# A change to a kernel

A Trainium2 kernel in Tile for eight cores. Each change is traced through the code before it is run; then its result is given, and at the end why.

## The inputs

From the reference program:

~~~python
kernel_name = 'mk_recurrent_d2_jaxref_r4_3d0aa8'
~~~

The reference program's inputs, by name, type and shape, before any split over the cores:

~~~text
L0_attn_x: bfloat16 [4, 2048, 256]
L0_attn_Ws: bfloat16 [16, 256]
L0_attn_bs: bfloat16 [16]
L0_attn_Wi: bfloat16 [16, 256]
L0_attn_bi: bfloat16 [16]
L0_attn_Wo: bfloat16 [256, 16]
L0_attn_bo: bfloat16 [256]
L0_attn_Wg: bfloat16 [256, 256]
L0_attn_bg: bfloat16 [256]
L0_attn_ln_w: bfloat16 [256]
L0_attn_ln_b: bfloat16 [256]
L0_attn_A: bfloat16 [16, 16]
L0_ffn_Win: bfloat16 [256, 64]
L0_ffn_bin_: bfloat16 [64]
L0_ffn_W1: bfloat16 [64, 16]
L0_ffn_b1: bfloat16 [64, 16]
L0_ffn_W2: bfloat16 [64, 16]
L0_ffn_b2: bfloat16 [64]
L0_ffn_Wout: bfloat16 [64, 256]
L0_ffn_bout: bfloat16 [256]
L1_attn_Wq: bfloat16 [256, 256]
L1_attn_bq: bfloat16 [256]
L1_attn_Wk: bfloat16 [256, 256]
L1_attn_bk: bfloat16 [256]
L1_attn_Wv: bfloat16 [256, 256]
L1_attn_bv: bfloat16 [256]
L1_ffn_wg: bfloat16 [256, 8]
L1_ffn_w1: bfloat16 [8, 256, 1024]
L1_ffn_b1: bfloat16 [8, 1024]
L1_ffn_w2: bfloat16 [8, 1024, 256]
L1_ffn_b2: bfloat16 [8, 256]
~~~

## The kernel

This version passes the check below. Parts that the changes do not touch are left out, as marked.

~~~python
import numpy as np
import concourse.bass as bass
import concourse.tile as tile
from concourse import mybir
from concourse.replica_groups import get_cc_xor_peer_info
BF = mybir.dt.bfloat16
F16 = mybir.dt.float16
F32 = mybir.dt.float32
U16 = mybir.dt.uint16
U32 = mybir.dt.uint32
I32 = mybir.dt.int32
ALU = mybir.AluOpType
ACT = mybir.ActivationFunctionType
AX = mybir.AxisListType
G8 = [list(range(8))]
EPS = 1e-5
W = 16
NC_ = 128 + W
CAP = 384
NH = CAP // 128
def input_shard_spec():
    return {}
def _bf(a):
    import ml_dtypes
    return np.ascontiguousarray(a.astype(ml_dtypes.bfloat16))
def _const_bf():
    p = np.arange(128)[:, None]
    m = np.arange(128)[None, :]
    return _bf(np.concatenate([p == m, p < m, np.broadcast_to(m, (128, 128)), p // 16 == np.arange(8)[None, :]], 1).astype(np.float32))
def _const_sel():
    p = np.arange(128)[:, None, None]
    q = np.arange(8)[None, :, None]
    m = np.arange(128)[None, None, :]
    return np.ascontiguousarray((p == 16 * q + m % 16).astype(np.float16).reshape(128, 1024))
def _pid_table():
    t = np.zeros((8, 128, 41), np.float32)
    p = np.arange(128)
    for c in range(8):
        t[c, :, 0] = 1.0
        if c == 0:
            t[c, :64, 0] = 0.0
        t[c, :, 1:9] = (np.arange(8) < c)[None, :]
        t[c, :, 9:17] = (p[:, None] // 16 == np.arange(8)[None, :])
        t[c, :, 33:41] = (p[:, None] // 8 == np.arange(8)[None, :])
        t[c, :, 17:33] = np.arange(16)[None, :] * 128 + p[:, None] + 1
    return t.reshape(8, 128 * 41)
def kernel(tc, ins, outs):
    nc = tc.nc
    V, S, P, T = nc.vector, nc.scalar, nc.gpsimd, nc.tensor
    x, out = ins["L0_attn_x"], outs[0]
    cst_d = nc.inline_tensor(_const_bf(), name="cst_tab")
    sel_d = nc.inline_tensor(_const_sel(), name="sel_tab")
    pid_d = nc.inline_tensor(_pid_table(), name="pid_tab")
    from contextlib import ExitStack
    es = ExitStack()
    with es:
        sb = es.enter_context(tc.sbuf_pool(name="sb", bufs=1))
        wk = es.enter_context(tc.sbuf_pool(name="wk", bufs=2))
        ps = es.enter_context(tc.psum_pool(name="ps", bufs=1))
        dr = es.enter_context(tc.tile_pool(name="dr", bufs=1, space=bass.MemoryType.DRAM))
        def mm_ps(shape=(128, 512), dt=F32):
            return ps.tile(list(shape), dt, tag="mm", bufs=4, name="mmps")
        def tp_ps(shape=(128, 512), dt=F32):
            return ps.tile(list(shape), dt, tag="tp", bufs=2, name="tpps")
        def rn_ps(shape=(128, 512), dt=F32):
            return ps.tile(list(shape), dt, tag="rn", bufs=2, name="rnps")
        def sbt(name, shape, dt=BF, tag=None):
            return sb.tile(list(shape), dt, name=name, tag=tag or name)
        pid = nc.sync.partition_id()
        xw = sbt("xw", [128, 9, 256], tag="X")
        xwin = x[:, bass.ds(pid * 256, 256), :].rearrange("b (h p) d -> h p b d", p=128)
        prev = (pid + 7) % 8
        nc.sync.dma_start(out=xw[:, 4:8, :], in_=xwin[1])
        cst = sbt("cst", [128, 392])
        nc.scalar.dma_start(out=cst[:], in_=cst_d[:, :])
        wg_n = sbt("wg_n", [128, 2, 256])
        nc.scalar.dma_start(out=wg_n[:], in_=ins["L0_attn_Wg"].rearrange("(m p) d -> p m d", p=128))
        wsi_n = sbt("wsi_n", [16, 2, 256])
        nc.scalar.dma_start(out=wsi_n[:, 0, :], in_=ins["L0_attn_Ws"][:, :])
        nc.scalar.dma_start(out=wsi_n[:, 1, :], in_=ins["L0_attn_Wi"][:, :])
        nc.sync.dma_start(out=xw[0:64, 8, :], in_=x[:, bass.ds(prev * 256 + 240, 16), :])
        nc.sync.dma_start(out=xw[64:128, 8, :], in_=x[:, bass.ds(pid * 256 + 112, 16), :])
        nc.sync.dma_start(out=xw[:, 0:4, :], in_=xwin[0])
        ptab = sbt("ptab", [128, 41], F32)
        nc.sync.dma_start(out=ptab[:], in_=pid_d[bass.ds(pid, 1), :].rearrange("o (p c) -> (o p) c", p=128))
        def load(name, shape, src, eng=None):
            t = sbt(name, shape)
            (eng or nc.sync).dma_start(out=t[:], in_=src)
            return t
        def twice(v):
            return v[:, :].unsqueeze(0).to_broadcast([2] + list(v.shape))
        def row(v):
            return v.rearrange("(o d) -> o d", o=1)
# ... lines 94 to 131 left out
        b2_n = load("b2_n", [8, 256], ins["L1_ffn_b2"][:, :])
        w1 = sbt("w1", [128, 8, 2, 1024])
        w2 = sbt("w2", [128, 8, 8, 256])
# ... lines 135 to 139 left out
        def l0(*dims):
            n = int(np.prod(dims))
            a = L0[:, l0off[0]:l0off[0] + n]
            l0off[0] += n
            names = "abcd"[:len(dims)]
            if len(dims) == 1:
                return a
            return a.rearrange("p (%s) -> p %s" % (" ".join(names), " ".join(names)), **{c: d for c, d in zip(names[1:], dims[1:])})
# ... lines 148 to 150 left out
        ga = l0(8, 256)
        wom = l0(8, 256)
        dg = l0(16, 128)
        wup = l0(2, 1152)
        ident = cst[:, 0:128]
        tri = cst[:, 128:256]
        iota = cst[:, 256:384]
        iota16 = sbt("iota16", [128, 64], F16)
        P.tensor_copy(iota16[:], iota[:, 0:64])
        hsel = cst[:, 384:392]
        mask8 = ptab[:, 9:17]
        maskt = ptab[0:64, 33:41]
        valr = ptab[:, 17:33]
        onesb = sbt("onesb", [128, 128])
        V.memset(onesb[:], 1.0)
        ones1 = onesb[0:1, :]
        V.memset(wup[:, 0, :], 0.0)
        V.memset(wup[:, 1, :], 0.0)
        powt = sbt("powt", [128, 8], F32)
        V.memset(powt[:], -0.5)
        st = sbt("st", [128, 9, 6], F32)
        mv = sbt("mv", [128, 9, 2], F32)
        va = sbt("va", [128, 2, 9], F32)
# ... lines 174 to 176 left out
        def norm0(a, b):
            for t in range(a, b):
                V.bn_stats(st[:, t, :], xw[:, t, :])
                V.bn_aggr(mv[:, t, :], st[:, t, :])
            V.tensor_scalar(va[:, 0, a:b], mv[:, a:b, 1], EPS, None, op0=ALU.add)
            V.scalar_tensor_tensor(va[:, 1, a:b], va[:, 0, a:b], EPS, mv[:, a:b, 1], op0=ALU.mult, op1=ALU.add)
            S.activation(sd[:, :, a:b], va[:, :, a:b], ACT.Sqrt)
            V.reciprocal(rr[:, :, a:b], sd[:, :, a:b])
            for t in range(a, b):
                V.tensor_scalar(xn2[:, t, :], xw[:, t, :], mv[:, t, 0:1], rr[:, 1, t:t + 1], op0=ALU.subtract, op1=ALU.mult)
        S.activation(sd[:, 0, 0:8], onesb[:, 0:8], ACT.Sqrt)
        ffnf = sbt("ffnf", [128, 50], F32)
        P.tensor_copy(ffnf[:, 32:48], ffn_n[:, 32:48])
        negb1 = sbt("negb1", [128, 16], F32)
        for h in range(16):
            P.tensor_scalar(dg[:, h, :], ident, ffnf[:, 32 + h:33 + h], None, op0=ALU.mult)
        norm0(4, 9)
        norm0(0, 4)
        jk1 = sbt("jk1", [128, 1], F32)
        S.activation(jk1[:], sd[:, 0, 0:1], ACT.Sigmoid)
        V.tensor_tensor(cc_[:], sd[:, 1, :], rr[:, 0, :], op=ALU.mult)
        lnf = sbt("lnf", [128, 2, 2], F32)
        V.tensor_copy(lnf[:], lnwb[:])
        wsi_s = sbt("wsi_s", [16, 256])
        P.tensor_tensor(wsi_s[:], wsi_n[:, 0, :], wsi_n[:, 1, :], op=ALU.add)
        pt = tp_ps((128, 2, 256), BF)
        for k in range(2):
            for m in range(2):
                T.transpose(pt[:, k, m * 128:(m + 1) * 128], wg_n[:, m, k * 128:(k + 1) * 128], ident)
        pt2 = rn_ps((128, 2, 16), BF)
        for k in range(2):
            T.transpose(pt2[:, k, :], wsi_s[:, k * 128:(k + 1) * 128], ident[0:16, 0:16])
        wgT = sbt("wgT", [128, 2, 256])
        wuT = sbt("wuT", [128, 2, 8, 16])
        for k in range(2):
            S.activation(wcat[:, k, 0:256], pt[:, k, :], ACT.Copy, scale=lnf[:, 0, k:k + 1])
        S.activation(wgT[:], pt[:], ACT.Copy)
        for k in range(2):
            V.tensor_scalar(wup[:, k, :].rearrange("p (g s) -> p g s", s=144)[:, :, 0:16], pt2[:, k, :].unsqueeze(1).to_broadcast([128, 8, 16]),
                            lnf[:, 0, k:k + 1], None, op0=ALU.mult)
        V.tensor_copy(wuT[:], pt2[:].unsqueeze(2).to_broadcast([128, 2, 8, 16]))
        bsr = sbt("bsr", [1, 8, 16])
        V.tensor_tensor(bsr[:], bsi[:, 0, :].unsqueeze(1).to_broadcast([1, 8, 16]), bsi[:, 1, :].unsqueeze(1).to_broadcast([1, 8, 16]), op=ALU.add)
        pbu = rn_ps((128, 1), F32)
        T.matmul(pbu[:], bsr[:].rearrange("p g n -> p (g n)"), onesb[0:1, 0:1], start=True, stop=False)
        for k in range(2):
            T.matmul(pbu[:], wuT[:, k].rearrange("p g n -> p (g n)"), lnwb[:, 1, k:k + 1], start=False, stop=(k == 1))
# ... lines 224 to 236 left out
        def trans(ts):
            pt = tp_ps((128, 2, 2, 128), BF)
            for j, t in enumerate(ts):
                for k in range(2):
                    T.transpose(pt[:, j, k, :], xn2[:, t, k * 128:(k + 1) * 128], ident)
            S.activation(xT[:, ts[0]:ts[0] + len(ts)], pt[:, 0:len(ts)], ACT.Copy)
# ... lines 243 to 252 left out
        U = sbt("U", [128, NC_])
# ... lines 254 to 259 left out
        def sweep(it):
            hp, hn = Hb[(it + 1) % 2], Hb[it % 2]
            pr = rn_ps((128, NC_))
            T.matmul(pr[:], ident, U[:], start=True, stop=False)
            T.matmul(pr[:], abdT[:], hp[:, 0:NC_], start=False, stop=True)
            S.activation(hn[:, 1:NC_ + 1], pr[:], ACT.Tanh)
        sw = [1]
        def sweeps(n):
            for _ in range(n):
                if sw[0] < W:
                    sweep(sw[0])
                    sw[0] += 1
# ... lines 272 to 275 left out
        c2 = sbt("c2", [128, 1], F32)
# ... lines 277 to 279 left out
        s_tm = sbt("s_tm", [128, 8, 64])
        psT = tp_ps((128, 4, 128), BF)
        for t in range(8):
            pm = mm_ps((128, 320))
            for k in range(2):
                T.matmul(pm[:], xT[:, t, k, :], wcat[:, k, :], start=(k == 0), stop=False, skip_group_check=True)
            T.matmul(pm[:, 0:256], ones1, brow[:], start=False, stop=True, skip_group_check=True)
            V.tensor_scalar(s_tm[:, t, :], pm[:, 256:320], cc_[:, t:t + 1], None, op0=ALU.mult)
            S.activation(ga[:, t, :], pm[:, 0:256], ACT.Sigmoid)
            if t % 2:
                j = t // 2
                T.transpose(psT[:, j, :], s_tm[:, 2 * j:2 * j + 2, :].rearrange("p a m -> p (a m)"), ident)
            sweeps(1)
        sT = sbt("sT", [128, 512])
        V.tensor_scalar(sT[:], psT[:].rearrange("p a b -> p (a b)"), ffnf[:, 48:49], None, op0=ALU.add)
        pG = mm_ps()
        for h in range(16):
            hh = wk.tile([128, 512], BF, name="hh", bufs=3)
            V.tensor_scalar(hh[:], sT[:], ffnf[:, h:h + 1], negb1[:, h:h + 1], op0=ALU.mult, op1=ALU.max)
            T.matmul(pG[:], dg[:, h, :], hh[:], start=(h == 0), stop=(h == 15))
            if h % 2:
                sweeps(1)
        sweeps(W)
        wo_r = sbt("wo_r", [128, 2, 8, 16])
        V.tensor_copy(wo_r[:], wo_n[:].unsqueeze(2).to_broadcast([128, 2, 8, 16]))
        pw = tp_ps((128, 2, 128), BF)
        for m in range(2):
            T.transpose(pw[:, m, :], wo_r[:, m].rearrange("p g n -> p (g n)"), ident)
# ... lines 308 to 311 left out
        H = Hb[(W - 1) % 2]
        wqkT = sbt("wqkT", [128, 3, 2, 256])
        for i in range(3):
            pt = tp_ps((128, 2, 256), BF)
            for k in range(2):
                for m in range(2):
                    T.transpose(pt[:, k, m * 128:(m + 1) * 128], wqkv_n[:, i, m, k * 128:(k + 1) * 128], ident)
            S.activation(wqkT[:, i], pt[:], ACT.Copy)
        b12T = sbt("b12T", [128, 64], F32)
        pt = tp_ps((128, 64), BF)
        T.transpose(pt[:], b1_n[:], ident[0:64, 0:64])
        V.tensor_copy(b12T[:], pt[:])
        bqkf = sbt("bqkf", [128, 2, 2], F32)
        V.tensor_scalar(bqkf[:, 0, :], bqk[:, 0, :], 0.25, None, op0=ALU.mult)
        V.tensor_copy(bqkf[:, 1, :], bqk[:, 1, :])
        gT = sbt("gT", [128, 4, 128])
        V.tensor_scalar(gT[:].rearrange("p a b -> p (a b)"), pG[:], c2[:], None, op0=ALU.add)
        for t in range(8):
            V.tensor_scalar(xn[:, t, :], xw[:, t, :], mv[:, t, 0:1], rr[:, 0, t:t + 1], op0=ALU.subtract, op1=ALU.mult)
        sc = sbt("sc", [128, 2, 4, 4, 16], F32)
        P.memset(sc[:], -1e30)
        fl = lambda a: a.rearrange("p a d -> p (a d)")
        x1 = sbt("x1", [128, 8, 256])
        st2 = sbt("st2", [128, 8, 6], F32)
        mv2 = sbt("mv2", [128, 8, 2], F32)
        rr2 = sbt("rr2", [128, 8], F32)
        y1n = sbt("y1n", [128, 8, 256], tag="A")
        xpkf = sbt("xpkf", [128, 1024], F32)
        xpk = xpkf[:].bitcast(BF).rearrange("p (c k) -> p c k", k=2)
        v = sbt("v", [128, 8, 256], tag="V")
        aw = sbt("aw", [128, 2, 4, 4, 16])
        am = sbt("am", [128, 2, 4, 16], F32)
        s1 = sbt("s1", [128, 8, 256], tag="S")
        pS2 = rn_ps((128, 2, 4, 4, 16))
        def att_v(q):
            pm = mm_ps()
            for j in range(2):
                t = 2 * q + j
                for k in range(2):
                    T.matmul(pm[:, 256 * j:256 * j + 256], xpk[:, 128 * t:128 * t + 128, k], wqkT[:, 2, k, :], start=(j == 0 and k == 0), stop=False, skip_group_check=True)
            T.matmul(pm[:], ones1, rep[:, 2].rearrange("p a d -> p (a d)"), start=False, stop=True, skip_group_check=True)
            S.activation(fl(v[:, 2 * q:2 * q + 2]), pm[:], ACT.Copy)
        def att_qk(i, m, c):
            pm = mm_ps()
            for k in range(2):
                T.matmul(pm[:], wqkT[:, i, k, 128 * m:128 * m + 128], xpk[:, 512 * c:512 * c + 512, k], start=(k == 0), stop=(k == 1))
            S.activation(qkT[:, i, m, 512 * c:512 * c + 512], pm[:], ACT.Identity, bias=bqkf[:, i, m:m + 1], scale=0.25 if i == 0 else 1.0)
        pL = rn_ps((128, 8, 8))
        mx = sbt("mx", [128, 8, 8], F32)
        mi = sbt("mi", [128, 8, 8], U32)
# ... lines 362 to 364 left out
        for q in range(4):
            qq = slice(2 * q, 2 * q + 2)
            pf = mm_ps()
            T.matmul(pf[:], ones1, rep[:, 1].rearrange("p a d -> p (a d)"), start=True, stop=False)
            T.matmul(pf[:], gT[:, q, :], fl(wout2[:]), start=False, stop=True)
            gf = wk.tile([128, 512], BF, name="gf")
            S.activation(gf[:], pf[:], ACT.Silu)
            P.tensor_tensor(fl(xB[:, qq]), gf[:], fl(xn[:, qq]), op=ALU.mult)
            V.tensor_tensor(fl(xA[:, qq]), gf[:], fl(ga[:, qq]), op=ALU.mult)
        for q in range(4):
            qq = slice(2 * q, 2 * q + 2)
            po = mm_ps()
            T.matmul(po[:], ones1, rep[:, 0].rearrange("p a d -> p (a d)"), start=True, stop=False)
            T.matmul(po[:], H[:, W + 1:W + 129], fl(wom[:, qq]), start=False, stop=True)
            V.tensor_tensor(fl(xB[:, qq]), fl(xB[:, qq]), fl(xw[:, qq]), op=ALU.add)
            o1 = wk.tile([128, 512], BF, name="o1")
            V.tensor_tensor(o1[:], po[:], fl(xA[:, qq]), op=ALU.mult)
            V.tensor_tensor(fl(x1[:, qq]), o1[:], fl(xB[:, qq]), op=ALU.add)
            for t in (2 * q, 2 * q + 1):
                V.bn_stats(st2[:, t, :], x1[:, t, :])
                V.bn_aggr(mv2[:, t, :], st2[:, t, :])
            V.tensor_scalar(rr2[:, qq], mv2[:, qq, 1], EPS, None, op0=ALU.add)
            P.tensor_tensor(rr2[:, qq], rr2[:, qq], powt[:, 0:2], op=ALU.pow)
            V.scalar_tensor_tensor(nm2[:, qq], mv2[:, qq, 0], -1.0, rr2[:, qq], op0=ALU.mult, op1=ALU.mult)
            for t in (2 * q, 2 * q + 1):
                S.activation(y1n[:, t, :], x1[:, t, :], ACT.Identity, bias=nm2[:, t:t + 1], scale=rr2[:, t:t + 1])
            pt = tp_ps((128, 2, 2, 128), BF)
            for j in range(2):
                for k in range(2):
                    T.transpose(pt[:, j, k, :], y1n[:, 2 * q + j, k * 128:(k + 1) * 128], ident)
            S.activation(xpk[:, 256 * q:256 * q + 256, :].rearrange("p (t c) k -> p t k c", c=128), pt[:], ACT.Copy)
            for t in (2 * q, 2 * q + 1):
                for k in range(2):
                    T.matmul(pL[:, t, :], xpk[:, 128 * t:128 * t + 128, k], wr[:, k, :], start=(k == 0), stop=(k == 1), skip_group_check=True)
            for t in (2 * q, 2 * q + 1):
                V.max_with_indices(mx[:, t, :], mi[:, t, :], pL[:, t, :])
        pe_order = tc.manual_schedule(engines={mybir.EngineType.PE})
        pe_order.__enter__()
        L1 = sbt("L1", [128, 16384], tag="Y")
        ohl = L1[:, 0:2048].bitcast(F16).rearrange("p (i c) -> p i c", c=128)
        ohv = L1[:, 2048:3072].bitcast(F16).rearrange("p (i c) -> p i c", c=64)
        qkT = L1[:, 3072:7168].rearrange("p (i m c) -> p i m c", i=2, m=2)
        ei = sbt("ei", [128, 2, 8], F32)
        V.tensor_copy(ei[:], mi[:, :, 0:2].rearrange("p t k -> p k t"))
        O = sbt("O", [128, 2, 8, 8])
        V.tensor_tensor(O[:], iota[:, 0:8].unsqueeze(1).unsqueeze(1).to_broadcast([128, 2, 8, 8]),
                        ei[:].unsqueeze(3).to_broadcast([128, 2, 8, 8]), op=ALU.is_equal)
        M = sbt("M", [128, 8, 8])
        V.tensor_tensor(M[:], O[:, 0], O[:, 1], op=ALU.add)
        att_qk(0, 0, 0)
        att_qk(1, 0, 0)
        pk = rn_ps((128, 8, 8))
        T.matmul(pk[:].rearrange("p t e -> p (t e)"), tri, M[:].rearrange("p t e -> p (t e)"), start=True, stop=False, skip_group_check=True)
        for t in range(7):
            T.matmul(pk[:, t + 1:8, :], onesb[:], M[:, t:t + 1, :].to_broadcast([128, 7 - t, 8]), start=False, stop=(t == 6), skip_group_check=True)
        att_qk(0, 1, 0)
        att_qk(1, 1, 0)
        slp = sbt("slp", [128, 2, 8, 8], F32)
        V.tensor_tensor(slp[:], O[:], pk[:].unsqueeze(1).to_broadcast([128, 2, 8, 8]), op=ALU.mult)
        slot = sbt("slot", [128, 16], F32)
        V.tensor_reduce(slot[:], slp[:].rearrange("p k t e -> p (k t) e"), axis=AX.X, op=ALU.add)
        sli = sbt("sli", [128, 2, 16], I32)
        V.tensor_copy(sli[:, 0, :], slot[:])
        V.tensor_single_scalar(sli[:, 1, :], sli[:, 0, :], 7, op=ALU.arith_shift_right)
        hi = sbt("hi", [128, 16], F32)
        V.tensor_copy(hi[:], sli[:, 1, :])
        lo = sbt("lo", [128, 16], F32)
        V.scalar_tensor_tensor(lo[:], hi[:], -128.0, slot[:], op0=ALU.mult, op1=ALU.add)
        hc = sbt("hc", [128, 16], F32)
        V.scalar_tensor_tensor(hc[:], ei[:].rearrange("p k t -> p (k t)"), 8.0, hi[:], op0=ALU.mult, op1=ALU.add)
        hv16 = sbt("hv16", [128, 16], F16)
        V.tensor_copy(hv16[:], hc[:])
        V.tensor_tensor(ohv, iota16[:, 0:64].unsqueeze(1).to_broadcast([128, 16, 64]), hv16[:].unsqueeze(2).to_broadcast([128, 16, 64]), op=ALU.is_equal)
        for c in ((0, 0), (1, 0), (0, 1), (1, 1)):
            att_qk(*c, 1)
        pS = rn_ps((128, 64))
        for i in range(16):
            if i % 4 == 3:
                P.tensor_scalar(ohl[:, i, :], iota, lo[:, i:i + 1], valr[:, i:i + 1], op0=ALU.is_equal, op1=ALU.mult)
            else:
                V.tensor_scalar(ohl[:, i, :], iota, lo[:, i:i + 1], valr[:, i:i + 1], op0=ALU.is_equal, op1=ALU.mult)
        for n, i in enumerate([0, 1, 2, 4, 5, 6, 8, 9, 3, 7, 10, 12, 11, 13, 14, 15]):
            T.matmul(pS[:], ohl[:, i, :], ohv[:, i, :], start=(n == 0), stop=(n == 15))
        isk1 = sbt("isk1", [128, 64], F32)
        V.tensor_scalar(isk1[:], pS[:], 1025.0, -1024.0, op0=ALU.is_ge, op1=ALU.mult)
        gx = sbt("gx", [128, 64], F32)
        V.scalar_tensor_tensor(gx[:], pS[:], -1.0, isk1[:], op0=ALU.add, op1=ALU.add)
        g16 = sbt("g16", [128, 64], F16)
        V.tensor_scalar(g16[:], gx[:], 0.0, None, op0=ALU.max)
        pI = rn_ps((128, 8, 64))
        for q in range(8):
            T.matmul(pI[:, q, :], selq[:, q, :], g16[:], start=True, stop=True)
        gix = sbt("gix", [128, 64, 8], U16)
        V.tensor_copy(gix[:, 0:8], pI[:, :, 0:8].rearrange("p q c -> p c q"))
        V.tensor_copy(gix[:, 8:64], pI[:, :, 8:64].rearrange("p q c -> p c q"))
        for q in range(4):
            att_v(q)
        pe_order.__exit__(None, None, None)
        sidx = sbt("sidx", [128, 64], I32)
        V.tensor_scalar(sidx[:], pS[:], -1.0, None, op0=ALU.add)
        def att_score(hf, i):
            pd = wk.tile([128, 2, 4, 128], BF, name="pd", tag="pdav")
            for m in range(2):
                qa = qkT[:, 0, m, 512 * hf + 128 * i:512 * hf + 128 * i + 128]
                ka = qkT[:, 1, m, 512 * hf:512 * hf + 128 * (i + 1)].rearrange("p (j c) -> p j c", c=128)
                V.tensor_tensor(pd[:, m, 0:i + 1, :], ka, qa.unsqueeze(1).to_broadcast([128, i + 1, 128]), op=ALU.mult)
            for j in range(i + 1):
                for m in range(2):
                    T.matmul(pS2[:, hf, i, j, 8 * m:8 * m + 8], pd[:, m, j, :], hsel, start=True, stop=True, skip_group_check=True)
            V.tensor_copy(sc[:, hf, i, 0:i + 1, :], pS2[:, hf, i, 0:i + 1, :])
        def att_soft():
            scr = sc[:].rearrange("p f i j h -> p (f i) j h")
            amr = am[:].rearrange("p f i h -> p (f i) h")
            V.tensor_reduce(amr, sc[:].rearrange("p f i j h -> p (f i) h j"), axis=AX.X, op=ALU.max)
            V.tensor_tensor(scr, scr, amr.unsqueeze(2).to_broadcast([128, 8, 4, 16]), op=ALU.subtract)
            S.activation(sc[:], sc[:], ACT.Exp)
            V.tensor_reduce(amr, sc[:].rearrange("p f i j h -> p (f i) h j"), axis=AX.X, op=ALU.add)
            V.tensor_scalar(am[:], am[:], 1.0, None, op0=ALU.add)
            V.reciprocal(am[:], am[:])
            V.tensor_tensor(aw[:].rearrange("p f i j h -> p (f i) j h"), scr, amr.unsqueeze(2).to_broadcast([128, 8, 4, 16]), op=ALU.mult)
        def att_out(hf, i):
            pv = tp_ps((128, 256))
            av = wk.tile([128, 4, 16, 16], BF, name="av", tag="pdav")
            V.tensor_tensor(av[:, 0:i + 1], v[:, 4 * hf:4 * hf + i + 1, :].rearrange("p j (h d) -> p j h d", d=16),
                            aw[:, hf, i, 0:i + 1, :].unsqueeze(3).to_broadcast([128, i + 1, 16, 16]), op=ALU.mult)
            for j in range(i + 1):
                T.matmul(pv[:], ident, av[:, j].rearrange("p h d -> p (h d)"), start=(j == 0), stop=(j == i))
            S.activation(s1[:, 4 * hf + i, :], pv[:], ACT.Copy)
        pieces = [lambda hf=hf, i=i: att_score(hf, i) for hf in range(2) for i in range(4)]
        pieces.append(att_soft)
        pieces += [lambda hf=hf, i=i: att_out(hf, i) for hf in range(2) for i in range(4)]
        pC = tp_ps((128, 2, 4, 8))
        for h in range(2):
            T.matmul(pC[:], onesb[:], O[:, :, 4 * h:4 * h + 4, :], start=(h == 0), stop=(h == 1))
        cnt = sbt("cnt", [128, 64], F32)
        V.tensor_copy(cnt[:], pC[:].rearrange("p k b e -> p (k b e)"))
        call = sbt("call", [128, 8, 64], F32)
        allo = [dr.tile([7, 128, 512], BF, name="allo%d" % q) for q in range(4)]
        osb = sbt("osb", [128, 8, 256], tag="A")
        gt = sbt("gt", [128, 2, 8], F32)
        gMT = sbt("gMT", [8, 8, 128])
        def gates(cc):
            pK = tp_ps((128, 2, 2, 4, 8))
            T.matmul(pK[:].rearrange("p k h b e -> p (k h b e)"), tri, O[:].rearrange("p k t e -> p (k t e)"), start=True, stop=False, skip_group_check=True)
            T.matmul(pK[:, :, 1], onesb[:], O[:, :, 0:4, :], start=False, stop=True, skip_group_check=True)
            tot = sbt("tot", [128, 64], F32)
            V.tensor_reduce(tot[:], call[:].rearrange("p r c -> p c r"), axis=AX.X, op=ALU.add)
            cw = sbt("cw", [128, 8, 64], F32)
            V.tensor_tensor(cw[:], call[:], ptab[:, 1:9].unsqueeze(2).to_broadcast([128, 8, 64]), op=ALU.mult)
            off = sbt("off", [128, 8, 8], F32)
            V.tensor_reduce(off[:].rearrange("p a e -> p (a e)"), cw[:].rearrange("p r c -> p c r"), axis=AX.X, op=ALU.add)
            totv = tot[:].rearrange("p (a e) -> p a e", e=8)
            for a in range(1, 7):
                V.tensor_tensor(totv[:, a], totv[:, a], totv[:, a - 1], op=ALU.add)
            V.tensor_tensor(off[:, 1:8], off[:, 1:8], totv[:, 0:7], op=ALU.add)
            pos = sbt("pos", [128, 2, 2, 4, 8], F32)
            for k in range(2):
                V.tensor_tensor(pos[:, k], pK[:, k], off[:, 4 * k:4 * k + 4].unsqueeze(1).to_broadcast([128, 2, 4, 8]), op=ALU.add)
            V.tensor_tensor(pos[:].rearrange("p k h b e -> p (k h b e)"), pos[:].rearrange("p k h b e -> p (k h b e)"), O[:].rearrange("p k t e -> p (k t e)"), op=ALU.mult)
            posk = sbt("posk", [128, 2, 8], F32)
            V.tensor_reduce(posk[:].rearrange("p k t -> p (k t)"), pos[:].rearrange("p k h b e -> p (k h b) e"), axis=AX.X, op=ALU.add)
            V.tensor_scalar(posk[:], posk[:], 2048.0, None, op0=ALU.is_lt)
            dl = sbt("dl", [128, 8], F32)
            V.tensor_tensor(dl[:], mx[:, :, 0], mx[:, :, 1], op=ALU.subtract)
            S.activation(dl[:], dl[:], ACT.Tanh, scale=0.5)
            V.tensor_scalar(gt[:, 0], dl[:], 0.5, 0.5, op0=ALU.mult, op1=ALU.add)
            V.tensor_scalar(gt[:, 1], dl[:], -0.5, 0.5, op0=ALU.mult, op1=ALU.add)
            V.tensor_tensor(gt[:], gt[:], posk[:], op=ALU.mult)
            gO = sbt("gO", [128, 2, 8, 8], F32)
            V.tensor_tensor(gO[:], O[:], gt[:].unsqueeze(3).to_broadcast([128, 2, 8, 8]), op=ALU.mult)
            gM = sbt("gM", [128, 64])
            V.tensor_tensor(gM[:], gO[:, 0].rearrange("p t e -> p (t e)"), gO[:, 1].rearrange("p t e -> p (t e)"), op=ALU.add)
            pg = tp_ps((8, 8, 128), BF)
            for t in range(8):
                T.transpose(pg[:, t, :], gM[:, 8 * t:8 * t + 8], ident)
            V.tensor_copy(gMT[:], pg[:])
        Yd = dr.tile([2048, 256], BF, name="Yd")
        def evac(i, o, p, b, relu):
            if i % 5 in (1, 3):
                if relu:
                    V.tensor_scalar(o, p, b, 0.0, op0=ALU.add, op1=ALU.max)
                else:
                    V.tensor_scalar(o, p, b, None, op0=ALU.add)
            else:
                S.activation(o, p, ACT.Relu if relu else ACT.Identity, bias=b)
        def gather(e, s0, ns):
            xe = wk.tile([128, CAP], F32, name="xe")
            P.indirect_copy(xe[:, 0:ns], xpkf[:], gix[:, 8 * e + s0 // 128:8 * e + (s0 + ns) // 128, :].rearrange("p a q -> p (a q)"), i_know_this_is_slow=True)
            return xe
        def expert(e, s0, ns, nfill, xe, views):
            xv = xe[:].bitcast(BF).rearrange("p (c k) -> p c k", k=2)
            he = wk.tile([128, 8, CAP], BF, name="he", bufs=2)
            for m in range(8):
                pm = mm_ps((128, CAP))
                for k in range(2):
                    T.matmul(pm[:, 0:ns], w1[:, e, k, 128 * m:128 * m + 128], xv[:, 0:ns, k], start=(k == 0), stop=(k == 1))
                evac(m, he[:, m, 0:ns], pm[:, 0:ns], b12T[:, 8 * e + m:8 * e + m + 1], True)
                if m in (3, 7):
                    for _ in range(nfill):
                        if pieces:
                            pieces.pop(0)()
            for j in range(ns // 128):
                py = tp_ps((128, 256))
                for m in range(8):
                    T.matmul(py[:], he[:, m, 128 * j:128 * j + 128], w2[:, e, m, :], start=(m == 0), stop=(m == 7))
                ye = wk.tile([128, 256], BF, name="ye", bufs=4)
                V.tensor_copy(ye[:], py[:]) if j % 2 else S.activation(ye[:], py[:], ACT.Copy)
                c = 8 * e + s0 // 128 + j
                sc_i = P.indirect_dma_start(views[:], bass.IndirectOffsetOnAxis(ap=sidx[:, c:c + 1], axis=0), ye[:], None,
                                            bounds_check=2047, oob_is_err=False)
                tc.declare_no_dep(sc_i.ins, group="scatter", reason="every token of a choice is in one slot, so the rows differ")
                tc.add_to_no_dep_group("scatter", sc_i.ins)
        with tc.collective(replica_groups=G8, shared_outs=[call[:]] + [a[:] for a in allo], sems=5) as cc:
            n = cc.remote_dma_broadcast_einops(call[:], cnt[:], remote_sem=cc.sems[0], repeat="R p f -> S p R f")
            cc.wait_inc(cc.sems[0], n, acquire=[call[:]])
            xes = [gather(0, 0, CAP), gather(1, 0, CAP)]
            for e in range(8):
                expert(e, 0, CAP, 1 + (e % 2), xes[e], Yd)
                if e < 6:
                    xes.append(gather(e + 2, 0, CAP))
                if e == 5:
                    gates(cc)
            while pieces:
                pieces.pop(0)()
            for q in range(4):
                qq = slice(2 * q, 2 * q + 2)
                yg = wk.tile([128, 2, 2, 256], BF, name="yg")
                for k in range(2):
                    nc.sync.dma_start(out=yg[:, k], in_=Yd[1024 * k + 256 * q:1024 * k + 256 * q + 256, :].rearrange("(t p) d -> p t d", p=128))
                z = wk.tile([128, 2, 256], BF, name="z", tag="sf")
                pb2 = mm_ps()
                for j in range(2):
                    t = 2 * q + j
                    T.matmul(pb2[:, 256 * j:256 * j + 256], gMT[:, t, :], b2_n[:], start=True, stop=True, skip_group_check=True)
                    V.scalar_tensor_tensor(z[:, j, :], yg[:, 0, j, :], gt[:, 0, t:t + 1], pb2[:, 256 * j:256 * j + 256], op0=ALU.mult, op1=ALU.add)
                    V.scalar_tensor_tensor(z[:, j, :], yg[:, 1, j, :], gt[:, 1, t:t + 1], z[:, j, :], op0=ALU.mult, op1=ALU.add)
                th = wk.tile([128, 512], BF, name="th", tag="gf")
                S.activation(th[:], fl(z[:]), ACT.Silu)
                zs = wk.tile([128, 512], BF, name="zs", tag="o1")
                V.tensor_tensor(zs[:], th[:], fl(s1[:, qq]), op=ALU.mult)
                V.tensor_tensor(fl(osb[:, qq]), zs[:], fl(x1[:, qq]), op=ALU.add)
                base = 128 * (q // 2)
                bsl = slice(2 * (q % 2), 2 * (q % 2) + 2)
                for arm in tc.SwitchCoreId([mybir.EngineType.Pool, mybir.EngineType.SP], n=128):
                    r = arm.logical % 8
                    if r == 0:
                        tot0 = 0
                        for s in range(1, 8):
                            tot0 += bin(get_cc_xor_peer_info(arm.logical ^ s, s, node_id_4=arm.node_id_4).peer_dma_mask).count("1")
                        nc.sync.dma_start(out=out[bsl, base:base + 128, :].rearrange("b p d -> p b d"), in_=osb[:, qq])
                        cc.wait_inc(cc.sems[1 + q], tot0, acquire=[allo[q][:]])
                        outr = out[:, 256:2048, :].rearrange("b (r c) d -> b r c d", c=256)
# ... lines 617 to 622 left out
~~~

## The check

Each version is built for the chip and then run in the instruction-level simulator with its race detector on. The run must end, and the outputs must be finite and agree with the reference within bounds. A version can fail by a data race, a semaphore race, a deadlock, NaN or inf, wrong values, a read of memory that it has not written, or a refusal by the build. The simulator fills memory that was never written with NaN and refuses most reads of bytes that still belong to an earlier tile. Tile gives a tile its slot at its first write; tiles of one tag take their slots in the order in which the code first writes them, while other ready work may be reordered; a deadlock over slots is found when the kernel is built.

## Change 1, to the kernel above

~~~diff
--- before.py
+++ after.py
@@ -164,6 +164,9 @@
         onesb = sbt("onesb", [128, 128])
         V.memset(onesb[:], 1.0)
         ones1 = onesb[0:1, :]
+        warm = mm_ps((128, 4, 128))
+        for i in range(30):
+            T.matmul(warm[:], onesb[:], onesb[:].unsqueeze(1).to_broadcast([128, 4, 128]), start=True, stop=True)
         V.memset(wup[:, 0, :], 0.0)
         V.memset(wup[:, 1, :], 0.0)
         powt = sbt("powt", [128, 8], F32)
@@ -197,15 +200,14 @@
         V.tensor_tensor(cc_[:], sd[:, 1, :], rr[:, 0, :], op=ALU.mult)
         lnf = sbt("lnf", [128, 2, 2], F32)
         V.tensor_copy(lnf[:], lnwb[:])
-        wsi_s = sbt("wsi_s", [16, 256])
-        P.tensor_tensor(wsi_s[:], wsi_n[:, 0, :], wsi_n[:, 1, :], op=ALU.add)
         pt = tp_ps((128, 2, 256), BF)
         for k in range(2):
             for m in range(2):
                 T.transpose(pt[:, k, m * 128:(m + 1) * 128], wg_n[:, m, k * 128:(k + 1) * 128], ident)
-        pt2 = rn_ps((128, 2, 16), BF)
+        pt2 = rn_ps((128, 2, 16))
         for k in range(2):
-            T.transpose(pt2[:, k, :], wsi_s[:, k * 128:(k + 1) * 128], ident[0:16, 0:16])
+            for i in range(2):
+                T.matmul(pt2[:, k, :], wsi_n[:, i, k * 128:(k + 1) * 128], ident[0:16, 0:16], start=(i == 0), stop=(i == 1), skip_group_check=True)
         wgT = sbt("wgT", [128, 2, 256])
         wuT = sbt("wuT", [128, 2, 8, 16])
         for k in range(2):
@@ -290,6 +292,8 @@
                 j = t // 2
                 T.transpose(psT[:, j, :], s_tm[:, 2 * j:2 * j + 2, :].rearrange("p a m -> p (a m)"), ident)
             sweeps(1)
+        jk2 = sbt("jk2", [128, 1])
+        S.activation(jk2[:], ga[:, 7, 0:1], ACT.Silu)
         sT = sbt("sT", [128, 512])
         V.tensor_scalar(sT[:], psT[:].rearrange("p a b -> p (a b)"), ffnf[:, 48:49], None, op0=ALU.add)
         pG = mm_ps()
@@ -325,7 +329,7 @@
         V.tensor_scalar(bqkf[:, 0, :], bqk[:, 0, :], 0.25, None, op0=ALU.mult)
         V.tensor_copy(bqkf[:, 1, :], bqk[:, 1, :])
         gT = sbt("gT", [128, 4, 128])
-        V.tensor_scalar(gT[:].rearrange("p a b -> p (a b)"), pG[:], c2[:], None, op0=ALU.add)
+        S.activation(gT[:].rearrange("p a b -> p (a b)"), pG[:], ACT.Identity, bias=c2[:])
         for t in range(8):
             V.tensor_scalar(xn[:, t, :], xw[:, t, :], mv[:, t, 0:1], rr[:, 0, t:t + 1], op0=ALU.subtract, op1=ALU.mult)
         sc = sbt("sc", [128, 2, 4, 4, 16], F32)
@@ -371,8 +375,6 @@
             S.activation(gf[:], pf[:], ACT.Silu)
             P.tensor_tensor(fl(xB[:, qq]), gf[:], fl(xn[:, qq]), op=ALU.mult)
             V.tensor_tensor(fl(xA[:, qq]), gf[:], fl(ga[:, qq]), op=ALU.mult)
-        for q in range(4):
-            qq = slice(2 * q, 2 * q + 2)
             po = mm_ps()
             T.matmul(po[:], ones1, rep[:, 0].rearrange("p a d -> p (a d)"), start=True, stop=False)
             T.matmul(po[:], H[:, W + 1:W + 129], fl(wom[:, qq]), start=False, stop=True)
@@ -402,7 +404,7 @@
         pe_order.__enter__()
         L1 = sbt("L1", [128, 16384], tag="Y")
         ohl = L1[:, 0:2048].bitcast(F16).rearrange("p (i c) -> p i c", c=128)
-        ohv = L1[:, 2048:3072].bitcast(F16).rearrange("p (i c) -> p i c", c=64)
+        ohv = L1[:, 2048:2560].bitcast(F16).rearrange("p (i c) -> p i c", c=32)
         qkT = L1[:, 3072:7168].rearrange("p (i m c) -> p i m c", i=2, m=2)
         ei = sbt("ei", [128, 2, 8], F32)
         V.tensor_copy(ei[:], mi[:, :, 0:2].rearrange("p t k -> p k t"))
@@ -431,13 +433,15 @@
         lo = sbt("lo", [128, 16], F32)
         V.scalar_tensor_tensor(lo[:], hi[:], -128.0, slot[:], op0=ALU.mult, op1=ALU.add)
         hc = sbt("hc", [128, 16], F32)
-        V.scalar_tensor_tensor(hc[:], ei[:].rearrange("p k t -> p (k t)"), 8.0, hi[:], op0=ALU.mult, op1=ALU.add)
+        V.scalar_tensor_tensor(hc[:], ei[:].rearrange("p k t -> p (k t)"), 4.0, hi[:], op0=ALU.mult, op1=ALU.add)
+        far = sbt("far", [128, 16], F32)
+        V.tensor_scalar(far[:], hi[:], 4.0, 512.0, op0=ALU.is_ge, op1=ALU.mult)
         hv16 = sbt("hv16", [128, 16], F16)
-        V.tensor_copy(hv16[:], hc[:])
-        V.tensor_tensor(ohv, iota16[:, 0:64].unsqueeze(1).to_broadcast([128, 16, 64]), hv16[:].unsqueeze(2).to_broadcast([128, 16, 64]), op=ALU.is_equal)
+        V.tensor_tensor(hv16[:], hc[:], far[:], op=ALU.add)
+        V.tensor_tensor(ohv, iota16[:, 0:32].unsqueeze(1).to_broadcast([128, 16, 32]), hv16[:].unsqueeze(2).to_broadcast([128, 16, 32]), op=ALU.is_equal)
         for c in ((0, 0), (1, 0), (0, 1), (1, 1)):
             att_qk(*c, 1)
-        pS = rn_ps((128, 64))
+        pS = rn_ps((128, 32))
         for i in range(16):
             if i % 4 == 3:
                 P.tensor_scalar(ohl[:, i, :], iota, lo[:, i:i + 1], valr[:, i:i + 1], op0=ALU.is_equal, op1=ALU.mult)
@@ -445,22 +449,20 @@
                 V.tensor_scalar(ohl[:, i, :], iota, lo[:, i:i + 1], valr[:, i:i + 1], op0=ALU.is_equal, op1=ALU.mult)
         for n, i in enumerate([0, 1, 2, 4, 5, 6, 8, 9, 3, 7, 10, 12, 11, 13, 14, 15]):
             T.matmul(pS[:], ohl[:, i, :], ohv[:, i, :], start=(n == 0), stop=(n == 15))
-        isk1 = sbt("isk1", [128, 64], F32)
+        isk1 = sbt("isk1", [128, 32], F32)
         V.tensor_scalar(isk1[:], pS[:], 1025.0, -1024.0, op0=ALU.is_ge, op1=ALU.mult)
-        gx = sbt("gx", [128, 64], F32)
+        gx = sbt("gx", [128, 32], F32)
         V.scalar_tensor_tensor(gx[:], pS[:], -1.0, isk1[:], op0=ALU.add, op1=ALU.add)
-        g16 = sbt("g16", [128, 64], F16)
+        g16 = sbt("g16", [128, 32], F16)
         V.tensor_scalar(g16[:], gx[:], 0.0, None, op0=ALU.max)
-        pI = rn_ps((128, 8, 64))
+        pI = rn_ps((128, 8, 32))
         for q in range(8):
             T.matmul(pI[:, q, :], selq[:, q, :], g16[:], start=True, stop=True)
-        gix = sbt("gix", [128, 64, 8], U16)
+        gix = sbt("gix", [128, 32, 8], U16)
         V.tensor_copy(gix[:, 0:8], pI[:, :, 0:8].rearrange("p q c -> p c q"))
-        V.tensor_copy(gix[:, 8:64], pI[:, :, 8:64].rearrange("p q c -> p c q"))
-        for q in range(4):
-            att_v(q)
+        V.tensor_copy(gix[:, 8:32], pI[:, :, 8:32].rearrange("p q c -> p c q"))
         pe_order.__exit__(None, None, None)
-        sidx = sbt("sidx", [128, 64], I32)
+        sidx = sbt("sidx", [128, 32], I32)
         V.tensor_scalar(sidx[:], pS[:], -1.0, None, op0=ALU.add)
         def att_score(hf, i):
             pd = wk.tile([128, 2, 4, 128], BF, name="pd", tag="pdav")
@@ -490,7 +492,8 @@
             for j in range(i + 1):
                 T.matmul(pv[:], ident, av[:, j].rearrange("p h d -> p (h d)"), start=(j == 0), stop=(j == i))
             S.activation(s1[:, 4 * hf + i, :], pv[:], ACT.Copy)
-        pieces = [lambda hf=hf, i=i: att_score(hf, i) for hf in range(2) for i in range(4)]
+        pieces = [lambda q=q: att_v(q) for q in range(4)]
+        pieces += [lambda hf=hf, i=i: att_score(hf, i) for hf in range(2) for i in range(4)]
         pieces.append(att_soft)
         pieces += [lambda hf=hf, i=i: att_out(hf, i) for hf in range(2) for i in range(4)]
         pC = tp_ps((128, 2, 4, 8))
@@ -498,11 +501,28 @@
             T.matmul(pC[:], onesb[:], O[:, :, 4 * h:4 * h + 4, :], start=(h == 0), stop=(h == 1))
         cnt = sbt("cnt", [128, 64], F32)
         V.tensor_copy(cnt[:], pC[:].rearrange("p k b e -> p (k b e)"))
+        ce = sbt("ce", [128, 8], F32)
+        V.tensor_reduce(ce[:], cnt[:].rearrange("p (a e) -> p e a", e=8), axis=AX.X, op=ALU.add)
+        nreg = sbt("nreg", [1, 2, 8], I32)
+        nrf = sbt("nrf", [1, 2, 8], F32)
+        V.tensor_scalar(nreg[:, 0, :], ce[0:1, :], 1.0, float(CAP), op0=ALU.max, op1=ALU.min)
+        V.tensor_scalar(nrf[:, 1, :], ce[0:1, :], 256.0, 255.0, op0=ALU.is_gt, op1=ALU.mult)
+        V.tensor_scalar(nreg[:, 1, :], nrf[:, 1, :], 1.0, None, op0=ALU.add)
+        shp = []
+        PE = mybir.EngineType.PE
+        for e in range(8):
+            nn = nc.values_load(nreg[0:1, 0, e:e + 1], engines=(PE,), min_val=1, max_val=CAP)
+            n2 = nc.values_load(nreg[0:1, 1, e:e + 1], engines=(PE,), min_val=1, max_val=256)
+            rg = [T.shape_register(3 * e + i) for i in range(3)]
+            ms = T.move_shape(rg, [[(2, nn)], [(1, nn)], [(1, n2)]])
+            shp.append(rg)
         call = sbt("call", [128, 8, 64], F32)
         allo = [dr.tile([7, 128, 512], BF, name="allo%d" % q) for q in range(4)]
         osb = sbt("osb", [128, 8, 256], tag="A")
         gt = sbt("gt", [128, 2, 8], F32)
         gMT = sbt("gMT", [8, 8, 128])
+        dgt = L1[:, 7168:9216].rearrange("p (i c) -> p i c", c=128)
+        yga = L1[:, 9216:13312].rearrange("p (q k j d) -> p q k j d", q=4, k=2, j=2)
         def gates(cc):
             pK = tp_ps((128, 2, 2, 4, 8))
             T.matmul(pK[:].rearrange("p k h b e -> p (k h b e)"), tri, O[:].rearrange("p k t e -> p (k t e)"), start=True, stop=False, skip_group_check=True)
@@ -538,6 +558,8 @@
             for t in range(8):
                 T.transpose(pg[:, t, :], gM[:, 8 * t:8 * t + 8], ident)
             V.tensor_copy(gMT[:], pg[:])
+            for i in range(16):
+                V.tensor_scalar(dgt[:, i, :], ident, gt[:, i // 8, i % 8:i % 8 + 1], None, op0=ALU.mult)
         Yd = dr.tile([2048, 256], BF, name="Yd")
         def evac(i, o, p, b, relu):
             if i % 5 in (1, 3):
@@ -549,7 +571,7 @@
                 S.activation(o, p, ACT.Relu if relu else ACT.Identity, bias=b)
         def gather(e, s0, ns):
             xe = wk.tile([128, CAP], F32, name="xe")
-            P.indirect_copy(xe[:, 0:ns], xpkf[:], gix[:, 8 * e + s0 // 128:8 * e + (s0 + ns) // 128, :].rearrange("p a q -> p (a q)"), i_know_this_is_slow=True)
+            P.indirect_copy(xe[:, 0:ns], xpkf[:], gix[:, 4 * e + s0 // 128:4 * e + (s0 + ns) // 128, :].rearrange("p a q -> p (a q)"), i_know_this_is_slow=True)
             return xe
         def expert(e, s0, ns, nfill, xe, views):
             xv = xe[:].bitcast(BF).rearrange("p (c k) -> p c k", k=2)
@@ -557,7 +579,8 @@
             for m in range(8):
                 pm = mm_ps((128, CAP))
                 for k in range(2):
-                    T.matmul(pm[:, 0:ns], w1[:, e, k, 128 * m:128 * m + 128], xv[:, 0:ns, k], start=(k == 0), stop=(k == 1))
+                    T.matmul(pm[:, 0:ns].shape_from_register(shp[e][1]), w1[:, e, k, 128 * m:128 * m + 128],
+                             xv[:, 0:ns, k].shape_from_register(shp[e][0]), start=(k == 0), stop=(k == 1))
                 evac(m, he[:, m, 0:ns], pm[:, 0:ns], b12T[:, 8 * e + m:8 * e + m + 1], True)
                 if m in (3, 7):
                     for _ in range(nfill):
@@ -566,10 +589,13 @@
             for j in range(ns // 128):
                 py = tp_ps((128, 256))
                 for m in range(8):
-                    T.matmul(py[:], he[:, m, 128 * j:128 * j + 128], w2[:, e, m, :], start=(m == 0), stop=(m == 7))
+                    o, r = py[:], w2[:, e, m, :]
+                    if j == 2:
+                        o, r = o.shape_from_register(shp[e][2]), r.shape_from_register(shp[e][2])
+                    T.matmul(o, he[:, m, 128 * j:128 * j + 128], r, start=(m == 0), stop=(m == 7))
                 ye = wk.tile([128, 256], BF, name="ye", bufs=4)
                 V.tensor_copy(ye[:], py[:]) if j % 2 else S.activation(ye[:], py[:], ACT.Copy)
-                c = 8 * e + s0 // 128 + j
+                c = 4 * e + s0 // 128 + j
                 sc_i = P.indirect_dma_start(views[:], bass.IndirectOffsetOnAxis(ap=sidx[:, c:c + 1], axis=0), ye[:], None,
                                             bounds_check=2047, oob_is_err=False)
                 tc.declare_no_dep(sc_i.ins, group="scatter", reason="every token of a choice is in one slot, so the rows differ")
@@ -577,29 +603,32 @@
         with tc.collective(replica_groups=G8, shared_outs=[call[:]] + [a[:] for a in allo], sems=5) as cc:
             n = cc.remote_dma_broadcast_einops(call[:], cnt[:], remote_sem=cc.sems[0], repeat="R p f -> S p R f")
             cc.wait_inc(cc.sems[0], n, acquire=[call[:]])
+            order = tc.issue_after(ms.ins)
+            order.__enter__()
             xes = [gather(0, 0, CAP), gather(1, 0, CAP)]
             for e in range(8):
-                expert(e, 0, CAP, 1 + (e % 2), xes[e], Yd)
+                expert(e, 0, CAP, 2 if e < 3 else 1, xes[e], Yd)
                 if e < 6:
                     xes.append(gather(e + 2, 0, CAP))
-                if e == 5:
+                if e == 4:
                     gates(cc)
             while pieces:
                 pieces.pop(0)()
+            order.__exit__(None, None, None)
+            for q in range(4):
+                for k in range(2):
+                    nc.sync.dma_start(out=yga[:, q, k], in_=Yd[1024 * k + 256 * q:1024 * k + 256 * q + 256, :].rearrange("(t p) d -> p t d", p=128))
             for q in range(4):
                 qq = slice(2 * q, 2 * q + 2)
-                yg = wk.tile([128, 2, 2, 256], BF, name="yg")
-                for k in range(2):
-                    nc.sync.dma_start(out=yg[:, k], in_=Yd[1024 * k + 256 * q:1024 * k + 256 * q + 256, :].rearrange("(t p) d -> p t d", p=128))
-                z = wk.tile([128, 2, 256], BF, name="z", tag="sf")
-                pb2 = mm_ps()
+                pz = mm_ps()
                 for j in range(2):
                     t = 2 * q + j
-                    T.matmul(pb2[:, 256 * j:256 * j + 256], gMT[:, t, :], b2_n[:], start=True, stop=True, skip_group_check=True)
-                    V.scalar_tensor_tensor(z[:, j, :], yg[:, 0, j, :], gt[:, 0, t:t + 1], pb2[:, 256 * j:256 * j + 256], op0=ALU.mult, op1=ALU.add)
-                    V.scalar_tensor_tensor(z[:, j, :], yg[:, 1, j, :], gt[:, 1, t:t + 1], z[:, j, :], op0=ALU.mult, op1=ALU.add)
+                    o = pz[:, 256 * j:256 * j + 256]
+                    T.matmul(o, gMT[:, t, :], b2_n[:], start=True, stop=False, skip_group_check=True)
+                    for k in range(2):
+                        T.matmul(o, dgt[:, 8 * k + t, :], yga[:, q, k, j, :], start=False, stop=(k == 1), skip_group_check=True)
                 th = wk.tile([128, 512], BF, name="th", tag="gf")
-                S.activation(th[:], fl(z[:]), ACT.Silu)
+                S.activation(th[:], pz[:], ACT.Silu)
                 zs = wk.tile([128, 512], BF, name="zs", tag="o1")
                 V.tensor_tensor(zs[:], th[:], fl(s1[:, qq]), op=ALU.mult)
                 V.tensor_tensor(fl(osb[:, qq]), zs[:], fl(x1[:, qq]), op=ALU.add)
~~~

### Trace

1. Hunks in order.
- `warm`: one `mm` tile, 30 matmuls from `onesb`.
- `wsi_s` goes; `pt2` becomes F32 and is filled by pairs of matmuls from `wsi_n`.
- `jk2`: Silu of `ga[:, 7, 0:1]`.
- `gT` moves to ScalarE with bias `c2`.
- The two q loops are merged (`pf`, `po`, `xA`, `xB`, `y1n`).
- Slot columns per expert go 8 to 4: `ohv`, `pS`, `isk1`, `gx`, `g16`, `pI`, `gix`, `sidx`; `far` is new.
- `att_v` moves into `pieces`.
- `ce`, `nreg`, `nrf`, PE registers, 24 shape registers, `ms`.
- `dgt`, `yga` are views in `L1`.
- Expert matmuls take register shapes.
- `issue_after(ms.ins)`; gates move to e == 4.
- The tail sums in PSUM, in `pz`.

2. Warm-up. The output is 4*128*4 = 2048 bytes, exactly one bank. `onesb` is memset just above. Each matmul has start=True, so nothing is read from old data. No reader exists, so the `mm` slot frees after the last matmul. The moving operand's zero step is a read, and it has 512 columns, the limit. Nothing breaks here.

3. `pt2`. Stationary `wsi_n[:, i, 128 columns]` on 16 partitions, moving `ident[0:16, 0:16]`: the output is [128, 16], the transpose. For k=0, i=0 starts and i=1 adds; only then does k=1 start. Its start clears the bank's bits but not data, as the Trainium skill's PSUM page states, and the k=0 group is complete. The sum Ws+Wi is formed in fp32. Both readers are VectorE, each with one PSUM input. Correct.

4. `gT` on ScalarE: a PSUM read, a [128,1] fp32 bias and an SBUF output are legal. `c2` is an F32 tile whose writer is in left-out lines, but the old line read it too, at the same place. `jk2` reads `ga[:, 7]`, written by the t=7 Sigmoid. Both close.

5. Merged loop. Does `y1n` (tag "A") wait on a tile read by later trips? The tags of `xn`, `xA`, `xB` are in left-out lines. In trip 0, `po`, `o1` and `x1` need nothing from trip 1. If the earlier holder of "A" were read in later trips, `gf` and `x1` of those trips could still be scheduled first, since they do not need `y1n`. `mm` holds 4, with `pf` and `po` each released by their own trip. The printed lines show no cycle.

6. Slot columns. `hc = 4*e + hi`. For hi=0..3, e=7 gives 28..31. For hi=4, e=0 would give 4, expert 1's column; `far` adds 512, giving 516, which no `iota16[:, 0:32]` entry equals. The maximum, 28+15+512 = 555, is exact in fp16. `ohv` needs 16*32 = 512 elements, and `L1[:, 2048:2560]` has 512. `gix[:, 4e:4e+3]` and `sidx` column `4e+j`, j=0..2, agree. Column 4e+3 is never gathered, consistent with CAP = 384. Unfilled slots give pS=0 and sidx=-1, which the bounded scatter is meant to drop, as before. Indices hold.

7. Pieces: 4+8+1+8 = 21. The fills are 4 each for e=0..2, that is 12, then 2 each for e=3..7, that is 10, so 22 in all and none is lost. `att_v` precedes every `att_out` in the list, so `v` is written before being read. The `mm` tile in `att_v` starts after the `pm` of m=3 or 7 has been evacuated in program order. Fine.

8. Counts. `cnt` is (k b e), so "p (a e) -> p e a" summed over a gives each expert's count in `ce`. `nreg[:, 0]` is clamped to 1..384. `nrf[:, 1]` is 255 if ce>256 and otherwise 0, so `nreg[:, 1]` is 256 or 1. Each part is written before its read; `nrf[:, 0]` is never read. The steps in `move_shape` are 2 for `xv[..., k]`, and 1 for `pm`, `py` and `w2`, which match the operands. Does an expert matmul run before its shape registers are set? `issue_after(ms.ins)` puts every PE instruction of the block behind the last move; the earlier moves are traced before it and likely issue before it. The Trainium skill does not say how many shape registers there are.

9. What do the shortened matmuls leave? Each core has 1024 tokens with 2 choices, 2048 in total, over 8 experts: the average is 256, so at least one expert has ce<=256. For such an expert nn<=256. The write is `pm[:, 0:ns].shape_from_register(shp[e][1])`, so columns 0..nn-1 only. The read is `evac(m, he[:, m, 0:ns], pm[:, 0:ns], ...)`, all 384. Columns nn..383 are at least 128 columns which this `pm` tile never wrote.

10. Who owns those bytes? The four `mm` slots rotate. Each was used earlier by full-width tiles such as `pf`, `po`, `att_qk` and `att_v`. Columns nn..383 therefore hold finite data of an earlier tile, not NaN. start=True clears bits over the bank, not data, so it does not claim or zero them. No memset of `pm` stands between.

11. The same holds for j == 2: with n2 = 1, `o` covers one column of `py`, and `V.tensor_copy(ye[:], py[:])` or the Copy activation reads 256. Columns 1..255 belong to the previous `tp` tile (another `py`, `pv` or `pg`). j=2 is even, so ScalarE reads them.

12. Would the values matter? Rows of slots >= nn have sidx = -1 and are not scattered. Columns of `he` >= nn feed only those output rows. Stale bf16 pairs read as fp32 are finite when the upper half is finite. So the outputs would be right on hardware; the only harm is the read. The check says that the simulator refuses most reads of bytes still belonging to an earlier tile, and both reads are of that kind, on every schedule.

13. Tail. `dgt` fills L1 7168..9215 and `yga` 9216..13311, inside 16384 and clear of `qkT`, which ends at 7168. `dgt` is written in gates at e=4. In `pz`, the j=0 group closes before the start of j=1 clears bits. The gates are rounded to bf16, a small error. The `yga` loads follow the scatters through tracked `Yd`. Sound.

14. Weighing. The indexing, counts, order and tail hold. The fault met first is expected at the first expert whose count is under 384, most likely e=0: `evac` reads `pm[:, nn:384]`, which the register-shaped matmul did not write and which holds an earlier `mm` tile's data. The forecast is a refused stale read. The doubt is whether the simulator counts a register-shaped write by its static extent; in that case the version would pass.

Verdict before the run: it reads memory that it has not written, or goes out of bounds (chance of passing: 47 in 100).

### Result

The version read memory that it had not written, or went out of bounds.

~~~text
concourse.bass_interp.WorkerFailure: Worker process crashed during simulation: 1 (exit code 1), 2 (exit code 1), 3 (exit code 1), 5 (exit code 1), 6 (exit code 1)
Worker 1 raised RuntimeError: Attempt to read data for psum tensor mmps_1140 (id: 69) accessed memory that's potentially conflicting with
- mmps_839 (line 62, id: 62)
(The other workers' errors are in this exception's `raised`, and on stderr.)
~~~

## Trying a fix

Steps 9 and 10 found this: `evac` reads all 384 columns of `mmps_1140`, and `mmps_839` still owns those beyond the count. Each read byte needs a write by its own tile: two kept, zeroed `pm` tiles. Step 11's `py` needs a memset at `j == 2`.

~~~diff
--- before.py
+++ after.py
@@ -562,4 +562,7 @@
                 V.tensor_scalar(dgt[:, i, :], ident, gt[:, i // 8, i % 8:i % 8 + 1], None, op0=ALU.mult)
         Yd = dr.tile([2048, 256], BF, name="Yd")
+        pmx = [mm_ps((128, CAP)) for _ in range(2)]
+        for pz0 in pmx:
+            V.memset(pz0[:], 0.0)
         def evac(i, o, p, b, relu):
             if i % 5 in (1, 3):
@@ -578,5 +581,5 @@
             he = wk.tile([128, 8, CAP], BF, name="he", bufs=2)
             for m in range(8):
-                pm = mm_ps((128, CAP))
+                pm = pmx[m % 2]
                 for k in range(2):
                     T.matmul(pm[:, 0:ns].shape_from_register(shp[e][1]), w1[:, e, k, 128 * m:128 * m + 128],
@@ -589,4 +592,6 @@
             for j in range(ns // 128):
                 py = tp_ps((128, 256))
+                if j == 2:
+                    V.memset(py[:], 0.0)
                 for m in range(8):
                     o, r = py[:], w2[:, e, m, :]
~~~

Columns past the count now hold zeros or an earlier expert's finite values in the same tile, and `py` holds zeros past column 0, so neither read touches another tile's bytes. Two of four `mm` slots stay held through the experts, leaving two for `att_v`; the printed order shows no cycle. The remaining risk is in the first use of register shapes, or a second fault in the tail that the early stop hid. A pass is more likely than not. Chance of passing: 73 in 100.

The patched version passed the check.

The run confirms that with two kept `pm` tiles and a zeroed `py` neither surplus read is refused; no run tested either hunk alone, nor was the patched version run on a chip. It cures the fault: the surplus columns read now hold their own tile's data. The values it changes reach only the surplus rows. The expert matmuls give up rotation over four `mm` slots for two tiles, and eight memsets precede the `j == 2` matmuls. "`py` holds zeros past column 0" is true only where `n2` is 1.

## Why change 1 failed

The deciding rule is the check's own: the simulator refuses most reads of bytes that still belong to an earlier tile, `evac`'s here among them. Before the change both expert matmuls wrote the full static width that their evacuations read, so a fresh tile on a rotated slot owned each byte by the time of the read.

On a chip, the PSUM page says unwritten bytes keep their data. Surplus columns reach only surplus rows, whose `sidx` is -1 and which are meant to be dropped, so only the checker objects as long as the scatter drops them; not run on a chip.

The trace in hindsight. Steps 9 and 10 decided it. Step 14's doubt, whether a register-shaped write counts by its static extent, is settled: it does not cover the full width.

Step 10 is partly false: "Each was used earlier by full-width tiles such as `pf`, `po`, `att_qk` and `att_v`." `att_v` now runs from `pieces`, first popped after m == 3 of expert 0, after the first four expert `pm` tiles, so it is not an earlier user for them.

Step 6 gives a wrong maximum: a slot number is at most 1023, so `hi` is at most 7 and `hv16` at most 28+7+512 = 547, not 555; the conclusion that it is exact in fp16 stands. Step 11's second instance at `py` is the same kind of read; the patched version answers it with a memset, and no run showed it alone. Step 5 rested on left-out tags. Step 12's harmlessness rests on the -1 rows being dropped, not run on a chip.

To carry over. When a matmul's output is shortened by a register but its evacuation keeps the static width, check who last owned the surplus PSUM columns; a rotating tag leaves them to an earlier tile unless each fresh tile is first written full width, while one persistent tile written full width once does not.
